# A change to a kernel

A Trainium2 kernel in raw Bass. Each change is traced through the code before it is run; then its result is given, and at the end why.

## The inputs

From the reference program:

~~~python
kernel_name = 'mk_flamingo_gated_d4_seqx_r8_4550b6'
~~~

The reference program's inputs, by name, type and shape:

~~~text
x: float32 [64, 64, 128]
ctx_1024: float32 [64, 64, 128]
fside_Bx16xSxS2_0: float32 [64, 16, 64, 64]
fside_SxS2_0: float32 [64, 64]
mask_Bx1xSxS2_ik1: int32 [64, 1, 64, 64]
mask_BxS2_bf0: bool [64, 64]
g_xattn: float32 [4]
g_ffn: float32 [4]
L0_xattn_Wq: float32 [128, 128]
L0_xattn_bq: float32 [128]
L0_xattn_Wk: float32 [128, 128]
L0_xattn_bk: float32 [128]
L0_xattn_Wv: float32 [128, 128]
L0_xattn_bv: float32 [128]
L0_xattn_Wo: float32 [128, 128]
L0_xattn_bo: float32 [128]
L0_ffn_Wg: float32 [128, 16]
L0_ffn_w1: float32 [16, 128, 512]
L0_ffn_w2: float32 [16, 512, 128]
L1_xattn_Wq: float32 [128, 128]
L1_xattn_bq: float32 [128]
L1_xattn_Wk: float32 [128, 128]
L1_xattn_bk: float32 [128]
L1_xattn_Wv: float32 [128, 128]
L1_xattn_bv: float32 [128]
L1_xattn_Wo: float32 [128, 128]
L1_xattn_bo: float32 [128]
L1_ffn_W_fc: float32 [512, 128]
L1_ffn_ln_w: float32 [512]
L1_ffn_ln_b: float32 [512]
L1_ffn_W_proj: float32 [128, 512]
L2_xattn_W: float32 [128, 128]
L2_xattn_b: float32 [128]
L2_ffn_gate_w: float32 [128, 8]
L2_ffn_gate_b: float32 [8]
L2_ffn_w1: float32 [8, 128, 512]
L2_ffn_b1: float32 [8, 512]
L2_ffn_w2: float32 [8, 512, 128]
L2_ffn_b2: float32 [8, 128]
L2_ffn_ln_g: float32 [128]
L2_ffn_ln_b: float32 [128]
L3_xattn_Wq: float32 [128, 512]
L3_xattn_Wkv: float32 [128, 1024]
L3_xattn_null_kv: float32 [2, 64]
L3_xattn_ln_q_g: float32 [512]
L3_xattn_ln_q_b: float32 [512]
L3_xattn_ln_out_g: float32 [512]
L3_xattn_ln_out_b: float32 [512]
L3_xattn_Wout: float32 [512, 128]
L3_ffn_Wr: float32 [128, 8]
L3_ffn_W1: float32 [8, 128, 512]
L3_ffn_W3: float32 [8, 128, 512]
L3_ffn_W2: float32 [8, 512, 128]
~~~

## The kernel

This version passes the check below. Parts that the changes do not touch are left out, as marked.

~~~python
from contextlib import ExitStack
import concourse.bass as bass
from concourse import mybir
F32 = mybir.dt.float32
BF16 = mybir.dt.bfloat16
I32 = mybir.dt.int32
U32 = mybir.dt.uint32
U8 = mybir.dt.uint8
ALU = mybir.AluOpType
ACT = mybir.ActivationFunctionType
AX = mybir.AxisListType
P = 128
B, S, D = 64, 64, 128
T = B * S
NT = T // P
H16, DH = 16, 8
HALF = H16 // 2
LN_EPS = 1e-5
UNROLL = 8
CHUNK = 256
# ... lines 21 to 30 left out
        sb = self.sb
# ... lines 32 to 37 left out
        self.ident = sb("ident", [P, P])
        self.ones = sb("ones", [1, P])
        self.gates = sb("gates", [P, 8])
        self.tables = {}
        for layer, slots, top in (("l0", T, 1), ("l2", 8 * L2_STRIDE + CHUNK, 2), ("l3", MAX_SLOTS, 2)):
            self.tables[layer, "in"] = nc.dram_tensor(f"{layer}_rows_in", (slots, ROW), F32).ap()
            self.tables[layer, "out"] = nc.dram_tensor(f"{layer}_rows_out", (top * T, D), F32).ap()
    def sb(self, name, shape, dt=F32):
        return self.ctx.enter_context(self.nc.sbuf_tensor(name, shape, dt))
# ... lines 47 to 56 left out
    def sb(self, name, shape, dt=F32):
        return self.ctx.enter_context(self.nc.sbuf_tensor(f"{self.name}_{name}", shape, dt))
    def ps(self, name, shape, dt=F32):
        return self.ctx.enter_context(self.nc.psum_tensor(f"{self.name}_{name}", shape, dt))
    def sem(self, name):
        self.sems.append(self.nc.alloc_semaphore(f"{self.name}_{name}"))
        return self.sems[-1]
def reused(eng, sem, value):
    if not isinstance(value, int) or value > 0:
        eng.wait_ge(sem, value)
def flat(ap):
    return ap.rearrange("b s d -> (b s) d")
def setup(nc, core, x_dram, ctx_dram, g_xattn, g_ffn):
    G = 4
    with Phase(nc, "setup") as ph:
        g_raw = ph.sb("g_raw", [P, 8])
        raw = ph.sb("raw", [P, 2, G, D])
        turned = [ph.ps(f"turned{k}", [P, G * P]) for k in range(2)]
        x_in, g_in, ctx_in = ph.sem("x_in"), ph.sem("g_in"), [ph.sem("ctx_in0"), ph.sem("ctx_in1")]
        filled, ident_done = ph.sem("filled"), ph.sem("ident_done")
        turned_ready, ctxT_done = ph.sem("turned_ready"), ph.sem("ctxT_done")
        summed, gates_done = ph.sem("summed"), ph.sem("gates_done")
        x_tiles = flat(x_dram).rearrange("(n p) d -> p n d", p=P)
        ctx_tiles = flat(ctx_dram).rearrange("(n p) d -> p n d", p=P)
        block = ph.ctx.enter_context(nc.Block())
        @block.sync
        def _(sp):
            sp.dma_start(raw[:, 0, :, :], ctx_tiles[:, 0:G, :]).then_inc(ctx_in[0], 16)
            sp.dma_start(core.x[:, :, :], x_tiles).then_inc(x_in, 16)
            sp.dma_start(g_raw[:, 0:4], g_xattn.rearrange("(a n) -> a n", a=1).broadcast_to([P, 4])).then_inc(g_in, 16)
            sp.dma_start(g_raw[:, 4:8], g_ffn.rearrange("(a n) -> a n", a=1).broadcast_to([P, 4])).then_inc(g_in, 16)
            for c in range(1, NT // G):
                if c >= 2:
                    sp.wait_ge(turned_ready, c - 1)
                sp.dma_start(raw[:, c % 2, :, :], ctx_tiles[:, c * G:(c + 1) * G, :]).then_inc(ctx_in[c % 2], 16)
        @block.gpsimd
        def _(pool):
            pool.memset(core.ident[:, :], 0.0).then_inc(filled, 1)
            pool.memset(core.ones[:, :], 1.0).then_inc(filled, 1)
            pool.wait_ge(filled, 2)
            pool.affine_select(out=core.ident[:, :], in_=core.ident[:, :], compare_op=ALU.not_equal, fill=1.0,
                               base=0, pattern=[[-1, P]], channel_multiplier=1).then_inc(ident_done, 1)
        @block.tensor
        def _(pe):
            pe.wait_ge(ident_done, 1)
            for c in range(NT // G):
                pe.wait_ge(ctx_in[c % 2], 16 * (c // 2 + 1))
                if c >= 2:
                    pe.wait_ge(ctxT_done, c - 1)
                for k in range(G):
                    last = nc.tensor.transpose(turned[c % 2][:, k * P:(k + 1) * P], raw[:, c % 2, k, :], core.ident[:, :])
                last.then_inc(turned_ready, 1)
        @block.scalar
        def _(act):
            act.wait_ge(g_in, 32)
            nc.scalar.activation(core.gates[:, :], g_raw[:, :], ACT.Tanh).then_inc(gates_done, 1)
            for c in range(NT // G):
                act.wait_ge(turned_ready, c + 1)
                nc.scalar.copy(core.ctxT[:, c * G * P:(c + 1) * G * P], turned[c % 2][:, :]).then_inc(ctxT_done, 1)
        @block.vector
        def _(dve):
            dve.wait_ge(x_in, 16)
            with dve.Fori(0, NT // UNROLL) as g:
                for j in range(UNROLL):
                    nc.vector.bn_stats(core.bn[:, g * UNROLL + j, :], core.x[:, g * UNROLL + j, :]).then_inc(summed, 1)
def statistics(nc, ph, core, name=""):
# ... lines 123 to 129 left out
        V = nc.vector
# ... lines 131 to 135 left out
        V.scalar_tensor_tensor(out=gap[:, :], in0=gap[:, :], scalar=0.25, in1=gap[:, :], op0=ALU.mult, op1=ALU.mult).then_inc(stepped, 1)
# ... lines 137 to 151 left out
        V.scalar_tensor_tensor(out=core.nmr[:, :], in0=core.mean[:, :], scalar=-1.0, in1=core.rstd[:, :], op0=ALU.mult, op1=ALU.mult
                               ).then_inc(nmr_ready, 1)
        dve.wait_ge(nmr_ready, 1)
    return on_vector, nmr_ready
def attention16(nc, core, name, gate, w_dram, b_dram, neg_steps, side=None, fills=(), routing=None):
    G = 4
    HG = H16 // G
    R = P // G
    SIDE = 4
    with Phase(nc, name) as ph:
        w = ph.sb("w", [P, 4, D])
        bias = ph.sb("bias", [P, 3])
        bo = ph.sb("bo", [P, D])
        shift = ph.sb("shift", [P, D])
        which = ph.sb("which", [P, H16])
        own = ph.sb("own", [P, HG])
        xn = ph.sb("xn", [P, 2, D])
        xnT = ph.sb("xnT", [P, P])
        qT = ph.sb("qT", [P, 2, 2, S])
        kT = ph.sb("kT", [P, 2, S])
# ... lines 172 to 177 stand in the diff
        rden = ph.sb("rden", [P, H16])
        o = ph.sb("o", [P, D])
        oT = ph.sb("oT", [P, P])
        neg = ph.sb("neg", [P, NT, S])
        ps_s = ph.ps("ps_s", [P, G, 512])
        ps_t = ph.ps("ps_t", [P, HALF, P])
# ... lines 184 to 186 left out
        ps_o, ps_oT, ps_y = ps_b[:, 0:18 * HALF], ps_b[:, 2 * P:3 * P], ps_b[:, 3 * P:4 * P]
        scored = ps_s[:, :, 0:HG * S]
        side_buf = ph.sb("side", [P, SIDE, G, HG * S]) if side is not None else None
# ... lines 190 to 198 left out
        ps_l = ps_t[:, 4:8, :].rearrange("p j k -> p (j k)")
# ... lines 200 to 210 left out
        block = ph.ctx.enter_context(nc.Block())
# ... lines 212 to 217 left out
        def _(sp):
# ... lines 219 to 228 left out
            for t in range(NT):
# ... lines 230 to 232 left out
                if 2 <= t < 2 + len(fill_parts):
                    part, width = fill_parts[t - 2]
# ... lines 235 to 242 left out
        def _(pool):
# ... lines 244 to 271 left out
            def shifted(t):
                if not is_tile(t):
                    return
                pool.wait_ge(s["shift_gated"], 1)
                pool.wait_ge(s["xn_ready"], t + 1)
                pool.tensor_tensor(core.x[:, t, :], core.x[:, t, :], shift[:, :], ALU.add).then_inc(s["x_shifted"], 1)
# ... lines 278 to 293 left out
        def _(pe):
# ... lines 295 to 305 left out
                nc.tensor.transpose(ps_x, xn[:, t % 2, :], core.ident[:, :]).then_inc(s["xnT_ps"], 1)
            def project(t, tv):
# ... lines 308 to 311 left out
                if is_tile(tv):
                    reused(pe, s["k_ready"], min(t, NT))
                    reused(pe, s["v_ready"], 2 * tv)
                    for b in range(2):
                        for h in range(2):
                            last = nc.tensor.matmul(ps_v[64 * h:64 * h + 64, b * D:(b + 1) * D],
                                                    core.ctxT[:, tv * P + b * S:tv * P + (b + 1) * S], w[:, 2, :], start=True, stop=True)
                if is_tile(t) or is_tile(tv):
                    last.then_inc(s["qkv_ps"], 1)
            def scores(t):
                if not is_tile(t):
# ... lines 323 to 329 stand in the diff
                        last = nc.tensor.matmul(ps_s[64 * b:64 * b + 64, g, 0:HG * S], qT[rows, t % 2, b, :],
                                                kbd[rows, t % 2, b, :, :], start=True, stop=True)
                last.then_inc(s["s_ps"], 1)
# ... lines 333 to 366 left out
                nc.tensor.matmul(ps_y, oT[:, :], w[:, 3, :], start=True, stop=True).then_inc(s["y_ps"], 1)
# ... lines 368 to 385 left out
        def _(act):
# ... lines 387 to 423 left out
            def turned(t):
                if not is_tile(t):
                    return
                for k in range(2):
                    act.wait_ge(s["pT_ps"], 2 * t + k + 1)
                    reused(act, s["o_ps"], t)
                    nc.scalar.copy(pT[:, 4 * k:4 * k + 4, :], ps_t[:, 4 * k:4 * k + 4, :]).then_inc(s["pT_ready"], 1)
# ... lines 431 to 448 left out
        def _(dve):
# ... lines 450 to 458 left out
            V.tensor_tensor(shift[:, :], ps_y, bo[:, :], ALU.add).then_inc(s["shift_ready"], 1)
            dve.wait_ge(s["which_ready"], 2)
            V.tensor_reduce(own[:, :], which[:, :].rearrange("p (g h) -> p h g", g=G), AX.X, ALU.add).then_inc(s["own_ready"], 1)
            dve.wait_ge(s["shift_ready"], 1)
            V.tensor_scalar(shift[:, :], shift[:, :], core.gates[:, gate:gate + 1], None, ALU.mult).then_inc(s["shift_gated"], 1)
            neg_vector(dve)
            def masked(t):
# ... lines 466 to 491 stand in the diff
                if not is_tile(t):
                    return
# ... lines 494 to 500 left out
            def residual(t):
                if not is_tile(t):
                    return
                dve.wait_ge(s["x_shifted"], t + 1)
                dve.wait_ge(s["y_ps"], t + 1)
                V.scalar_tensor_tensor(out=core.x[:, t, :], in0=ps_y, scalar=core.gates[:, gate:gate + 1],
                                       in1=core.x[:, t, :], op0=ALU.mult, op1=ALU.add).then_inc(s["x_ready"], 1)
            def summed(t):
# ... lines 509 to 525 left out
            if routing is None:
                summed(NT - 1)
# ... lines 528 to 541 stand in the diff
        setup(nc, core, a["x"], a["ctx_1024"], a["g_xattn"], a["g_ffn"])
        def neg_of_mask(ph, neg, ready):
            raw = ph.sb("mask_raw", [P, NT, S], I32)
            mask_in = ph.sem("mask_in")
# ... lines 546 to 553 left out
        with Phase(nc, "l0f") as ph:
# ... lines 555 to 557 left out
                        routing=(r, a["L0_ffn_Wg"], T // 16, 4))
            if stop > 1:
# ... lines 560 to 567 stand in the diff
        self.rows_in, self.rows_out = core.tables[layer, "in"], core.tables[layer, "out"]
        self.slot = ph.sb("slot", [P, top, NT], U32)
        self.weight = ph.sb("weight", [P, top, NT])
# ... lines 571 to 573 left out
class Router:
    QUAD = 4
    def __init__(self, nc, ph, core, r, wg_dram, stride, bg_dram=None, cap=None, clamp=None):
        self.nc, self.core, self.r = nc, core, r
        self.wg_dram, self.bg_dram, self.stride, self.cap, self.clamp = wg_dram, bg_dram, stride, cap, clamp
        E, top, Q = r.experts, r.top, self.QUAD
        sb = lambda name, shape, dt=F32: ph.sb(f"rt_{name}", shape, dt)
# ... lines 581 to 585 left out
        self.before, self.ones = sb("before", [P, P]), sb("ones", [P, P])
# ... lines 587 to 592 left out
        self.best, self.at = sb("best", [P, top, NT]), sb("at", [P, Q])
# ... lines 594 to 610 left out
        self.steps, self.pool_steps = 0, 0
    def is_quad(self, q):
        return 0 <= q < NT // self.QUAD
    def tiles(self, q):
# ... lines 615 to 647 left out
            pool.tensor_copy(self.starts[:, :], self.starts_i[:, :]).then_inc(s["filled"], 1)
# ... lines 649 to 656 left out
        V, core, at = self.nc.vector, self.core, self.tiles(q)
# ... lines 658 to 660 left out
        V.tensor_tensor(gap, even, odd, ALU.subtract).then_inc(self.s["step"], 1)
        V.tensor_tensor(spread, core.bn[:, at, 2], core.bn[:, at, 5], ALU.add).then_inc(self.s["step"], 1)
        self.steps += 2
        self._step(dve, V.tensor_tensor(mean, even, odd, ALU.add))
        V.scalar_tensor_tensor(out=gap, in0=gap, scalar=0.25, in1=gap, op0=ALU.mult, op1=ALU.mult).then_inc(self.s["step"], 1)
# ... lines 666 to 674 left out
        V.scalar_tensor_tensor(out=self.nmr[:, at], in0=mean, scalar=-0.5, in1=self.rstd[:, at], op0=ALU.mult, op1=ALU.mult
                               ).then_inc(self.s["stats_ready"], 1)
# ... lines 677 to 684 left out
        s, at = self.s, self.tiles(q)
# ... lines 686 to 695 left out
        at = self.tiles(q)
# ... lines 697 to 702 left out
        s, core, at = self.s, self.core, self.tiles(q)
        gap, spread, mean, veps, half, _ = (ap[:, :] for ap in self.small)
# ... lines 705 to 709 left out
        def step(ins):
            self.pool_steps += 1
            ins.then_inc(s["pool_step"], 1)
            pool.wait_ge(s["pool_step"], self.pool_steps)
# ... lines 714 to 730 left out
    def normalise(self, act, q):
        if not self.is_quad(q):
            return
        act.wait_ge(self.s["stats_ready"], q + 1)
        top = self.r.top
        for t in range(q * self.QUAD, (q + 1) * self.QUAD):
            self.nc.scalar.activation(self.rows[:, t, :, 0:D], self.core.x[:, t, :].unsqueeze(1).broadcast_to([P, top, D]), ACT.Identity,
                                      scale=self.rstd[:, t:t + 1], bias=self.nmr[:, t:t + 1]).then_inc(self.s["rows_ready"], 1)
# ... lines 739 to 744 left out
    def turn(self, pe, q, ps):
        if not self.is_quad(q):
            return
        pe.wait_ge(self.s["rows_ready"], (q + 1) * self.QUAD)
        reused(pe, self.s["turned_ready"], q)
        for g in range(self.QUAD):
            last = self.nc.tensor.transpose(ps[:, g * P:(g + 1) * P], self.rows[:, q * self.QUAD + g, 0, 0:D], self.core.ident[:, :])
        last.then_inc(self.s["turned_ps"], 1)
    def turned(self, act, q, ps):
        if not self.is_quad(q):
            return
        act.wait_ge(self.s["turned_ps"], q + 1)
        reused(act, self.s["lg_ps"], q)
        self.nc.scalar.copy(self.xT[:, :], ps[:, 0:self.QUAD * P]).then_inc(self.s["turned_ready"], 1)
    def logits(self, pe, q, ps):
        if not self.is_quad(q):
            return
        E = self.r.experts
        pe.wait_ge(self.s["wg_in"], 16 if self.bg_dram is None else 32)
        pe.wait_ge(self.s["turned_ready"], q + 1)
        reused(pe, self.s["lg_read"], q)
        reused(pe, self.s["pos_read"], q)
        for g in range(self.QUAD):
            last = self.nc.tensor.matmul(ps[:, g * E:(g + 1) * E], self.xT[:, g * P:(g + 1) * P], self.wg[:, :], start=True, stop=True)
        last.then_inc(self.s["lg_ps"], 1)
# ... lines 770 to 772 left out
        V, E, at, s = self.nc.vector, self.r.experts, self.tiles(q), self.s
# ... lines 774 to 789 left out
        V, E, at, s = self.nc.vector, self.r.experts, self.tiles(q), self.s
# ... lines 791 to 827 left out
    def positions(self, pe, q, ps):
        if not self.is_quad(q):
            return
        E, Q, s = self.r.experts, self.QUAD, self.s
        pe.wait_ge(s["consts"], 8 if self.cap is None else 9)
        pe.wait_ge(s["member_ready"], q + 1)
        reused(pe, s["pos_read"], q)
        out = ps[:, 0:Q * E].rearrange("p (t e) -> p t e", e=E)
        self.nc.tensor.matmul(out, self.before[:, :], self.members(q), start=True, stop=False)
        pe.wait_ge(s["running_ready"], Q * q + Q)
        self.nc.tensor.matmul(out, self.ones[:, :], self.running[:, q % 2, 0:Q, :], start=False, stop=True).then_inc(s["pos_ps"], 1)
# ... lines 839 to 841 left out
        V, E, Q, at, s, top = self.nc.vector, self.r.experts, self.QUAD, self.tiles(q), self.s, self.r.top
# ... lines 843 to 880 left out
        V, E, NC, s, r = self.nc.vector, self.r.experts, MAX_SLOTS // CHUNK, self.s, self.r
# ... lines 882 to 928 left out
        V = self.nc.vector
# ... lines 930 to 936 left out
        V, w = self.nc.vector, self.r.weight
# ... lines 938 to 943 left out
def experts(nc, core, name, r, sets, inner, w1_dram, w2_dram, act_func, w3_dram=None, b1_dram=None, b2_dram=None, dynamic=False):
    F = w1_dram.shape[2]
    FC = F // P
    A = CHUNK // P
    BUFS = 4 if inner == 1 else 2
# ... lines 949 to 959 left out
        hT = ph.sb("hT", [P, 2, FC, CHUNK])
# ... lines 961 to 964 left out
        ps_y = [ph.ps(f"ps_y{k}", [P, 512]) for k in range(A)]
        w_in = [ph.sem(f"w_in{k}") for k in range(BUFS)]
        rows_in = [ph.sem(f"rows_in{k}") for k in range(ROWS)]
        stored = [ph.sem("stored0"), ph.sem("stored1")]
        xT_ps, xT_ready, h_ps, h_ready = ph.sem("xT_ps"), ph.sem("xT_ready"), ph.sem("h_ps"), ph.sem("h_ready")
        paced = ph.sem("paced")
        s_ready, y_ps, y_ready, target_ready = ph.sem("s_ready"), ph.sem("y_ps"), ph.sem("y_ready"), ph.sem("target_ready")
# ... lines 972 to 974 left out
        block = ph.ctx.enter_context(nc.Block())
# ... lines 976 to 1020 left out
            def turn(u, c):
                pe.wait_ge(rows_in[c % ROWS], u * (16 * (STEP // ROWS)) + 16 * (c // ROWS + 1))
                reused(pe, xT_ready, u * STEP + c)
                for a in range(A):
                    last = nc.tensor.transpose(ps_x[:, a * P:(a + 1) * P], rows[:, c % ROWS, a, 0:D], core.ident[:, :])
                last.then_inc(xT_ps, 1)
# ... lines 1027 to 1116 left out
def combine(nc, core, name, r, norm=None, gate=None):
    top = r.top
    GROUP = 8
    NG = NT // GROUP
    with Phase(nc, name) as ph:
        got = ph.sb("got", [P, top, NT, D])
        lnp = ph.sb("lnp", [P, 2, D])
        lnp_in, scaled, normed = ph.sem("lnp_in"), ph.sem("scaled"), ph.sem("normed")
        rows_arrived = [ph.sem(f"rows_arrived{g}") for g in range(NG)]
        added, summed = ph.sem("added"), ph.sem("summed")
        root_on_vector, nmr_ready = statistics(nc, ph, core)
        block = ph.ctx.enter_context(nc.Block())
        @block.sync
        def _(sp):
            if norm is not None:
                for k in range(2):
                    sp.dma_start(lnp[:, k, :], norm[k].rearrange("(a n) -> a n", a=1).broadcast_to([P, D])).then_inc(lnp_in, 16)
            tiles = r.rows_out.rearrange("(k n p) d -> k p n d", k=top, p=P)
            for g in range(NG):
                for k in range(top):
                    part = slice(g * GROUP, (g + 1) * GROUP)
                    sp.dma_start(got[:, k, part, :], tiles[k, :, part, :]).then_inc(rows_arrived[g], 16)
        @block.scalar
        def _(act):
            pass
        @block.vector
        def _(dve):
# ... lines 1144 to 1153 left out
            for g in range(NG):
                dve.wait_ge(rows_arrived[g], 16 * top)
                tiles = range(g * GROUP, (g + 1) * GROUP)
# ... lines 1157 to 1192 left out
def ternary_ffn(nc, core, name, gate, wfcT_dram, wprojT_dram, ln_w, ln_b):
    F = wfcT_dram.shape[1]
    FC = F // P
    with Phase(nc, name) as ph:
        wfc = ph.sb("wfc", [P, F])
        wproj = ph.sb("wproj", [P, FC, D])
        pos = ph.sb("pos", [P, F])
        neg = ph.sb("neg", [P, F])
        q_fc = ph.sb("q_fc", [P, F])
        q_proj = ph.sb("q_proj", [P, FC, D])
# ... lines 1203 to 1209 stand in the diff
        half = ph.sb("half", [P, 1])
# ... lines 1211 to 1217 stand in the diff
        ve = ph.sb("ve", [P, 2, 1])
        rs = ph.sb("rs", [P, 2, 1])
        ps_x = [ph.ps(f"ps_x{k}", [P, P]) for k in range(2)]
# ... lines 1221 to 1228 stand in the diff
            def run(t, k):
# ... lines 1230 to 1243 stand in the diff
            sp.dma_start(wproj[:, :, :], wprojT_dram.rearrange("(f p) d -> p f d", p=P)).then_inc(s["w_in"], 16)
            sp.dma_start(lnw[:, :], ln_w).then_inc(s["w_in"], 16)
            sp.dma_start(lnb[:, :], ln_b).then_inc(s["w_in"], 16)
        @block.gpsimd
        def _(pool):
            pool.memset(ones[:, :], 1.0).then_inc(s["filled"], 1)
            pool.memset(half[:, :], -0.5).then_inc(s["filled"], 1)
            pool.wait_ge(s["filled"], 2)
# ... lines 1252 to 1262 stand in the diff
            pe.wait_ge(s["summed0"], 2)
# ... lines 1264 to 1272 stand in the diff
                reused(pe, s["xnT_ready"], t - 1)
                nc.tensor.transpose(ps_x[k][:, :], xn[:, k, :], core.ident[:, :]).then_inc(s["xnT_ps"], 1)
            @for_tile
            def hidden(t, k):
                pe.wait_ge(s["xnT_ready"], t + 1)
                reused(pe, s["h_ready"], t - 1)
# ... lines 1279 to 1302 stand in the diff
            def turned_x(t, k):
                act.wait_ge(s["xnT_ps"], t + 1)
                reused(act, s["h_ps"], t - 1)
                nc.scalar.copy(xnT[:, k, :], ps_x[k][:, :]).then_inc(s["xnT_ready"], 1)
# ... lines 1307 to 1325 stand in the diff
            root_on_vector(dve)
            dve.wait_ge(s["w_in"], 64)
            for k, w in enumerate((wfc[:, :], wproj[:, :, :].rearrange("p f d -> p (f d)"))):
                V.tensor_reduce(sums[:, k:k + 1], w, AX.X, ALU.add, apply_absolute_value=True).then_inc(s["summed0"], 1)
            dve.wait_ge(s["sums_ps"], 1)
            V.tensor_scalar(thr[:, 0:2], ps_y[0][:, 0:2], 1.0 / (P * F), 1e-6, ALU.mult, ALU.add).then_inc(s["signs"], 1)
            dve.wait_ge(s["signs"], 1)
            V.tensor_scalar(thr[:, 2:4], thr[:, 0:2], -0.5, None, ALU.mult).then_inc(s["signs"], 1)
            dve.wait_ge(s["signs"], 2)
            V.tensor_scalar(thr[:, 0:2], thr[:, 0:2], 0.5, None, ALU.mult).then_inc(s["signs"], 1)
            dve.wait_ge(s["signs"], 3)
            for k, (w, q) in enumerate(((wfc[:, :], q_fc[:, :]), (wproj[:, :, :].rearrange("p f d -> p (f d)"), q_proj[:, :, :].rearrange("p f d -> p (f d)")))):
                n = 3 + 2 * k
                reused(dve, s["quantised"], k)
                V.tensor_scalar(pos[:, :], w, thr[:, k:k + 1], None, ALU.is_gt).then_inc(s["signs"], 1)
                V.tensor_scalar(neg[:, :], w, thr[:, 2 + k:3 + k], None, ALU.is_lt).then_inc(s["signs"], 1)
                dve.wait_ge(s["signs"], n + 2)
# ... lines 1343 to 1350 stand in the diff
                V.tensor_scalar(xn[:, k, :], core.x[:, t, :], core.mean[:, bass.ts(t, 1)], core.rstd[:, bass.ts(t, 1)],
                                ALU.subtract, ALU.mult).then_inc(s["xn_ready"], 1)
            @for_tile
            def variance(t, k):
                dve.wait_ge(s["h_ready"], t + 1)
                V.bn_stats(bn[:, k, :], h[:, k, :]).then_inc(s["bn_ready"], 1)
                dve.wait_ge(s["w_in"], 64)
                dve.wait_ge(s["bn_ready"], t + 1)
                V.bn_aggr(mv[:, k, :], bn[:, k, :]).then_inc(s["mv_ready"], 1)
# ... lines 1360 to 1383 stand in the diff
    CX = 4
    with Phase(nc, name) as ph:
# ... lines 1386 to 1388 left out
        neg = ph.sb("neg", [P, NT, P])
        across = ph.sb("across", [P, P])
        yp = ph.sb("yp", [P, 2, G * P])
# ... lines 1392 to 1395 left out
        s1 = ph.sb("s1", [P, G, P])
# ... lines 1397 to 1402 left out
        ps_c, ps_x, ps_p, ps_s, ps_t, ps_o = (ph.ps(n, [P, G * P]) for n in ("ps_c", "ps_x", "ps_p", "ps_s", "ps_t", "ps_o"))
        ps_r, ps_l = ph.ps("ps_r", [P, G * P]), ph.ps("ps_l", [P, 512])
        router = Router(nc, ph, core, r, gate_w, L2_STRIDE, bg_dram=gate_b)
# ... lines 1406 to 1409 left out
        block = ph.ctx.enter_context(nc.Block())
        def is_step(c):
            return 0 <= c < NSTEP
        @block.sync
        def _(sp):
            sp.dma_start(wT[:, :], wT_dram).then_inc(s["w_in"], 16)
            sp.dma_start(b[:, :], b_dram.rearrange("(r a) -> r a", a=1)).then_inc(s["w_in"], 16)
            src = pad_dram.rearrange("(a b) k -> a (b k)", a=1)
            sp.dma_start(pad[:, :, :, :].rearrange("p b n k -> p (b n k)"), src.broadcast_to([P, NT * P])).then_inc(s["pad_in"], 16)
            ctx_tiles = flat(ctx_dram).rearrange("(n p) d -> p n d", p=P)
            for k in range(CX):
                part = slice(k * NT // CX, (k + 1) * NT // CX)
                sp.dma_start(cx[:, part, :], ctx_tiles[:, part, :]).then_inc(cx_in[k], 16)
            router.load(sp)
            router.fill_tails(sp)
        @block.gpsimd
        def _(pool):
# ... lines 1427 to 1441 left out
        def _(pe):
# ... lines 1443 to 1447 left out
                nc.tensor.matmul(ps_c[:, :], wT[:, :], core.ctxT[:, c * G * P:(c + 1) * G * P], start=True, stop=True).then_inc(s["c_ps"], 1)
# ... lines 1449 to 1462 left out
            def scores(c):
# ... lines 1464 to 1468 left out
                for g in range(G):
                    at = slice(g * P, (g + 1) * P)
# ... lines 1471 to 1480 left out
            def values(c):
# ... lines 1482 to 1485 left out
                reused(pe, s["x_ready"], c * G)
                for g in range(G):
                    at = slice(g * P, (g + 1) * P)
                    last = nc.tensor.matmul(ps_o[:, at], pT[:, at], cx[:, c * G + g, :], start=True, stop=True)
# ... lines 1490 to 1503 stand in the diff
            nc.scalar.preload_act_table(ACT.Exp)
            act.wait_ge(s["w_in"], 32)
            def turned_x(c):
                if not is_step(c):
                    return
                act.wait_ge(s["xnT_ps"], c + 1)
                reused(act, s["p_ps"], c)
                nc.scalar.copy(xnT[:, :], ps_x[:, :]).then_inc(s["xnT_ready"], 1)
            def projected(c):
                if not is_step(c):
                    return
# ... lines 1515 to 1520 stand in the diff
                act.wait_ge(s["max_ready"], c + 1)
                reused(act, s["pT_ps"], c)
# ... lines 1523 to 1526 left out
            def turned(c):
                if not is_step(c):
                    return
                act.wait_ge(s["pT_ps"], c + 1)
# ... lines 1531 to 1554 stand in the diff
                for k in range(2):
                    V.scalar_tensor_tensor(out=neg[:, :, k * S:(k + 1) * S], in0=pad[:, k, :, :], scalar=MASKED,
                                           in1=across[:, k * S:(k + 1) * S].unsqueeze(1).broadcast_to([P, NT, S]),
# ... lines 1558 to 1568 left out
            def residual(c):
# ... lines 1570 to 1577 left out
                for g in range(G):
                    t = c * G + g
                    V.scalar_tensor_tensor(out=core.x[:, t, :], in0=ps_o[:, g * P:(g + 1) * P], scalar=rgate[:, g:g + 1],
                                           in1=core.x[:, t, :], op0=ALU.mult, op1=ALU.add).then_inc(s["x_ready"], 1)
                for g in range(G):
                    t = c * G + g
                    dve.wait_ge(s["x_ready"], t + 1)
# ... lines 1585 to 1599 stand in the diff
def linear_attention(nc, core, name, gate, wq_dram, wkv_dram, null_kv, lnq_g, lnq_b, lno_g, lno_b, wout_dram, r, wr_dram, cap, route_gate):
    HD = 64
    H = 8
    I = H * HD
    J = I // P
    E1 = HD + 1
    AHEAD = 4
    with Phase(nc, name) as ph:
# ... lines 1608 to 1615 left out
        w_out = ph.sb("w_out", [P, J, D])
# ... lines 1617 to 1619 left out
        ones = ph.sb("ones", [P, P])
        shift = ph.sb("shift", [P, D])
# ... lines 1622 to 1630 left out
        root = ph.sb("root", [P, NT + AHEAD, 2])
# ... lines 1632 to 1651 left out
        ps_q, ps_kv, ps_t = (ph.ps(n, [P, I]) for n in ("ps_q", "ps_kv", "ps_t"))
# ... lines 1653 to 1655 left out
        ps_x, ps_y, ps_m = ps_q[:, 0:P], ps_ym[:, 0:D], ps_ym[:, D:2 * D]
# ... lines 1657 to 1665 left out
        block = ph.ctx.enter_context(nc.Block())
        W_DMAS = 11
        router = Router(nc, ph, core, r, wr_dram, cap, cap=cap, clamp=1e4)
        ps_l = ps_ym[:, 2 * D:2 * D + 64]
# ... lines 1670 to 1728 left out
            def shifted(t):
                if not is_tile(t):
                    return
                pool.wait_ge(s["xn_ready"], t + 1)
                pool.tensor_tensor(core.x[:, t, :], core.x[:, t, :], shift[:, :], ALU.add).then_inc(s["x_shifted"], 1)
# ... lines 1734 to 1773 left out
                nc.tensor.transpose(ps_x, xn[:, t % 4, :], core.ident[:, :]).then_inc(s["xnT_ps"], 1)
# ... lines 1775 to 1963 left out
        def _(dve):
# ... lines 1965 to 1979 left out
            V.tensor_copy(shift[:, :], ps_ym[:, 0:D]).then_inc(s["shift_ready"], 1)
# ... lines 1981 to 2015 left out
                V.tensor_scalar(var[:, t, 0:1], qsq[:, t:t + 1], 0.0, LN_EPS, ALU.max, ALU.add).then_inc(s["ve_ready"], 1)
# ... lines 2017 to 2070 left out
            def residual(t):
                if not is_tile(t):
                    return
                dve.wait_ge(s["y_ps"], t + 1)
                dve.wait_ge(s["roots_ready"], t + AHEAD + 1)
                dve.wait_ge(s["x_shifted"], t + 1)
                V.scalar_tensor_tensor(out=core.x[:, t, :], in0=ps_y, scalar=root[:, t + AHEAD, 1:2], in1=core.x[:, t, :],
                                       op0=ALU.mult, op1=ALU.add).then_inc(s["x_ready"], 1)
            def summed(t):
# ... lines 2080 to 2083 left out
            for i in range(-6, NT + 9):
# ... lines 2085 to 2100 left out
                summed(i - 1)
                router.choose(dve, quad(i - 4))
                router.aggregate(dve, i - 1, s["summed"])
# ... lines 2104 to 2110 stand in the diff
        neg_in = ph.sem("neg_in")
        halved = ph.sem("halved")
# ... lines 2113 to 2145 left out
    with Phase(nc, "l3f") as ph:
        r = Routing(ph, core, "l3", 2, 8)
        linear_attention(nc, core, "l3a", 3, a["L3_xattn_Wq"], a["L3_xattn_Wkv"], a["L3_xattn_null_kv"], a["L3_xattn_ln_q_g"],
                         a["L3_xattn_ln_q_b"], a["L3_xattn_ln_out_g"], a["L3_xattn_ln_out_b"], a["L3_xattn_Wout"],
                         r, a["L3_ffn_Wr"], -(-T * 2 * 5 // (8 * 4)), 7)
# ... lines 2151 to 2157 stand in the diff
    "L1_xattn_Wq": lambda a: a.T,
    "L1_xattn_Wk": lambda a: a.T,
# ... lines 2160 to 2190 left out
~~~

## The check

Each version is built for the chip and then run in the instruction-level simulator with its race detector on. The run must end, and the outputs must be finite and agree with the reference within bounds. A version can fail by a data race, a semaphore race, a deadlock, NaN or inf, wrong values, a read of memory that it has not written, or a refusal by the build. The simulator fills memory that was never written with NaN and refuses most reads of bytes that still belong to an earlier tile.

## Change 1, to the kernel above

~~~diff
--- before.py
+++ after.py
@@ -172,6 +172,7 @@
         kbd = ph.sb("kbd", [P, 2, 2, HG, S])
         vbd = ph.sb("vbd", [P, 2, 2, HALF, 2, DH + 1])
         mx = ph.sb("mx", [P, H16])
+        s1 = ph.sb("s1", [P, G, HG * S])
         s2 = ph.sb("s2", [P, H16, S])
         p = ph.sb("p", [P, H16, S])
         pT = ph.sb("pT", [P, HALF, P])
@@ -323,7 +324,7 @@
                     return
                 pe.wait_ge(s["q_ready"], t + 1)
                 pe.wait_ge(s["kbd_ready"], t + 1)
-                reused(pe, s["s2_ready"], t)
+                reused(pe, s["masked"], t)
                 for g in range(G):
                     rows = slice(R * g, R * g + R)
                     for b in range(2):
@@ -466,26 +467,26 @@
                 if not is_tile(t):
                     return
                 dve.wait_ge(s["s_ps"], t + 1)
+                reused(dve, s["s2_ready"], t)
                 if side is None:
-                    at = scored.rearrange("p g (h k) -> p g h k", k=S)
-                    V.tensor_tensor(at, at, neg[:, t, :].unsqueeze(1).unsqueeze(1).broadcast_to([P, G, HG, S]), ALU.add
-                                    ).then_inc(s["masked"], 1)
+                    V.tensor_tensor(s1[:, :, :].rearrange("p g (h k) -> p g h k", k=S), scored.rearrange("p g (h k) -> p g h k", k=S),
+                                    neg[:, t, :].unsqueeze(1).unsqueeze(1).broadcast_to([P, G, HG, S]), ALU.add).then_inc(s["masked"], 1)
                 else:
                     dve.wait_ge(s["side_ready"], t + 1)
-                    V.scalar_tensor_tensor(out=scored, in0=side_buf[:, t % SIDE, :, :], scalar=2.0, in1=scored,
+                    V.scalar_tensor_tensor(out=s1[:, :, :], in0=side_buf[:, t % SIDE, :, :], scalar=2.0, in1=scored,
                                            op0=ALU.mult, op1=ALU.add).then_inc(s["masked"], 1)
             def maximum(t):
                 if not is_tile(t):
                     return
                 dve.wait_ge(s["masked"], t + 1)
-                V.tensor_reduce(mx[:, :].rearrange("p (g h) -> p g h", g=G), scored.rearrange("p g (h k) -> p g h k", k=S), AX.X, ALU.max
+                V.tensor_reduce(mx[:, :].rearrange("p (g h) -> p g h", g=G), s1[:, :, :].rearrange("p g (h k) -> p g h k", k=S), AX.X, ALU.max
                                 ).then_inc(s["max_ready"], 1)
             def centred(t):
                 if not is_tile(t):
                     return
                 dve.wait_ge(s["max_ready"], t + 1)
                 reused(dve, s["p_ready"], t)
-                V.tensor_tensor(s2[:, :, :].rearrange("p (g h) k -> p g h k", g=G), scored.rearrange("p g (h k) -> p g h k", k=S),
+                V.tensor_tensor(s2[:, :, :].rearrange("p (g h) k -> p g h k", g=G), s1[:, :, :].rearrange("p g (h k) -> p g h k", k=S),
                                 mx[:, :].rearrange("p (g h) -> p g h", g=G).unsqueeze(3).broadcast_to([P, G, HG, S]), ALU.subtract
                                 ).then_inc(s["s2_ready"], 1)
             def outputs(t):
@@ -528,14 +529,47 @@
             if routing is not None:
                 router.differences(dve)
                 router.single_weights(dve, route_gate)
-def store_x(nc, core, out):
-    with Phase(nc, "store") as ph:
-        stored = ph.sem("stored")
+def combine_and_store(nc, core, name, r, out):
+    GROUP = 4
+    NG = NT // GROUP
+    with Phase(nc, name) as ph:
+        got = ph.sb("got", [P, 2, NT, D])
+        part = ph.sb("part", [P, NT, D])
+        rows_arrived = [ph.sem(f"rows_arrived{g}") for g in range(NG)]
+        scaled, added, x_ready, stored = ph.sem("scaled"), ph.sem("added"), ph.sem("x_ready"), ph.sem("stored")
         block = ph.ctx.enter_context(nc.Block())
         @block.sync
         def _(sp):
-            sp.dma_start(flat(out).rearrange("(n p) d -> p n d", p=P), core.x[:, :, :]).then_inc(stored, 16)
-            sp.wait_ge(stored, 16)
+            tiles = r.rows_out.rearrange("(k n p) d -> k p n d", k=2, p=P)
+            for g in range(NG):
+                at = slice(g * GROUP, (g + 1) * GROUP)
+                for k in (1, 0):
+                    sp.dma_start(got[:, k, at, :], tiles[k, :, at, :]).then_inc(rows_arrived[g], 16)
+            x_tiles = flat(out).rearrange("(n p) d -> p n d", p=P)
+            for g in range(NG):
+                at = slice(g * GROUP, (g + 1) * GROUP)
+                sp.wait_ge(x_ready, (g + 1) * GROUP)
+                sp.dma_start(x_tiles[:, at, :], core.x[:, at, :]).then_inc(stored, 16)
+            sp.wait_ge(stored, 16 * NG)
+        @block.scalar
+        def _(act):
+            for t in range(NT):
+                if t % GROUP == 0:
+                    act.wait_ge(rows_arrived[t // GROUP], 32)
+                nc.scalar.activation(part[:, t, :], got[:, 1, t, :], ACT.Copy, scale=r.weight[:, 1, t:t + 1]).then_inc(scaled, 1)
+        @block.gpsimd
+        def _(pool):
+            for t in range(NT):
+                pool.wait_ge(scaled, t + 1)
+                pool.tensor_tensor(core.x[:, t, :], core.x[:, t, :], part[:, t, :], ALU.add).then_inc(added, 1)
+        @block.vector
+        def _(dve):
+            for t in range(NT):
+                if t % GROUP == 0:
+                    dve.wait_ge(rows_arrived[t // GROUP], 32)
+                dve.wait_ge(added, t + 1)
+                nc.vector.scalar_tensor_tensor(out=core.x[:, t, :], in0=got[:, 0, t, :], scalar=r.weight[:, 0, t:t + 1], in1=core.x[:, t, :],
+                                               op0=ALU.mult, op1=ALU.add).then_inc(x_ready, 1)
 def build(nc, a, out, stop):
     with ExitStack() as ctx:
         core = Core(nc, ctx)
@@ -560,8 +594,7 @@
                 experts(nc, core, "l0e", r, 16, 1, a["L0_ffn_w1"], a["L0_ffn_w2"], ACT.Relu)
                 combine(nc, core, "l0c", r)
         if stop > 2:
-            build_rest(nc, core, a, stop)
-        store_x(nc, core, out)
+            build_rest(nc, core, a, out, stop)
 class Routing:
     def __init__(self, ph, core, layer, top, experts):
         self.top, self.experts = top, experts
@@ -1203,7 +1236,7 @@
         w_out = ph.sb("w_out", [P, FC, D])
         lnw = ph.sb("lnw", [P, FC])
         lnb = ph.sb("lnb", [P, FC])
-        shift = ph.sb("shift", [1, D])
+        shift = ph.sb("shift", [P, D])
         sums = ph.sb("sums", [P, 2])
         thr = ph.sb("thr", [P, 4])
         ones = ph.sb("ones", [P, P])
@@ -1211,7 +1244,6 @@
         xn = ph.sb("xn", [P, 2, D])
         xnT = ph.sb("xnT", [P, 2, P])
         h = ph.sb("h", [P, 2, F])
-        hn = ph.sb("hn", [P, 2, F])
         hT = ph.sb("hT", [P, 2, F])
         bn = ph.sb("bn", [P, 2, 6])
         mv = ph.sb("mv", [P, 2, 2])
@@ -1221,8 +1253,8 @@
         ps_h = [ph.ps(f"ps_h{k}", [P, F]) for k in range(2)]
         ps_t = [ph.ps(f"ps_t{k}", [P, F]) for k in range(2)]
         ps_y = [ph.ps(f"ps_y{k}", [P, D]) for k in range(2)]
-        s = {n: ph.sem(n) for n in ("w_in filled summed0 sums_ps signs quantised shift_ps shift_ready xn_ready xnT_ps xnT_ready h_ps "
-                                    "h_ready bn_ready mv_ready ve_ready rs_ready hn_ready hT_ps hT_ready y_ps x_ready summed").split()}
+        s = {n: ph.sem(n) for n in ("w_in filled summed0 sums_ps signs quantised shift_ps shift_ready gated col_ps folded x_shifted xn_ready xnT_ps xnT_ready h_ps "
+                                    "h_ready bn_ready mv_ready ve_ready rs_ready hT_ps hT_ready y_ps x_ready summed").split()}
         root_on_vector, nmr_ready = statistics(nc, ph, core)
         block = ph.ctx.enter_context(nc.Block())
         def for_tile(part):
@@ -1230,14 +1262,6 @@
                 if not isinstance(t, int) or 0 <= t < NT:
                     part(t, k)
             return run
-        def steps(eng, step):
-            for t in range(-3, 4):
-                step(t, t % 2)
-            with eng.Fori(2, NT // 2 - 2) as u:
-                step(u * 2, 0)
-                step(u * 2 + 1, 1)
-            for t in range(NT - 4, NT + 1):
-                step(t, t % 2)
         @block.sync
         def _(sp):
             sp.dma_start(wfc[:, :], wfcT_dram).then_inc(s["w_in"], 16)
@@ -1252,11 +1276,16 @@
             @for_tile
             def root(t, k):
                 pool.wait_ge(s["ve_ready"], t + 1)
-                reused(pool, s["hn_ready"], t - 1)
+                reused(pool, s["x_ready"], t - 1)
                 pool.tensor_tensor(rs[:, k, :], ve[:, k, :], half[:, :], ALU.pow).then_inc(s["rs_ready"], 1)
-            def step(t, k):
-                root(t + 2, k)
-            steps(pool, step)
+            @for_tile
+            def shifted(t, k):
+                pool.wait_ge(s["shift_ready"], 1)
+                pool.wait_ge(s["xn_ready"], t + 1)
+                pool.tensor_tensor(core.x[:, t, :], core.x[:, t, :], shift[:, :], ALU.add).then_inc(s["x_shifted"], 1)
+            for t in range(-3, NT + 1):
+                root(t + 2, t % 2)
+                shifted(t + 2, t % 2)
         @block.tensor
         def _(pe):
             pe.wait_ge(s["filled"], 2)
@@ -1264,9 +1293,14 @@
             nc.tensor.matmul(ps_y[0][:, 0:2], ones[:, :], sums[:, :], start=True, stop=True).then_inc(s["sums_ps"], 1)
             pe.wait_ge(s["quantised"], 3)
             for f in range(FC):
-                last = nc.tensor.matmul(ps_y[0][0:1, 0:D], lnb[:, f:f + 1], q_proj[:, f, :], start=(f == 0), stop=(f == FC - 1))
+                last = nc.tensor.matmul(ps_y[0][:, 0:D], lnb[:, f:f + 1].broadcast_to([P, P]), q_proj[:, f, :], start=(f == 0), stop=(f == FC - 1))
             last.then_inc(s["shift_ps"], 1)
+            pe.wait_ge(s["gated"], 1)
+            for f in range(FC):
+                last = nc.tensor.matmul(ps_y[1][:, 0:D], ones[:, :], w_out[:, f, :], start=(f == 0), stop=(f == FC - 1))
+            last.then_inc(s["col_ps"], 1)
             pe.wait_ge(s["shift_ready"], 1)
+            pe.wait_ge(s["folded"], 1)
             @for_tile
             def turn_x(t, k):
                 pe.wait_ge(s["xn_ready"], t + 1)
@@ -1279,24 +1313,24 @@
                 nc.tensor.matmul(ps_h[k][:, :], xnT[:, k, :], q_fc[:, :], start=True, stop=True).then_inc(s["h_ps"], 1)
             @for_tile
             def turn_h(t, k):
-                pe.wait_ge(s["hn_ready"], t + 1)
+                pe.wait_ge(s["h_ready"], t + 1)
                 reused(pe, s["hT_ready"], t - 1)
                 for f in range(FC):
-                    last = nc.tensor.transpose(ps_t[k][:, f * P:(f + 1) * P], hn[:, k, f * P:(f + 1) * P], core.ident[:, :])
+                    last = nc.tensor.transpose(ps_t[k][:, f * P:(f + 1) * P], h[:, k, f * P:(f + 1) * P], core.ident[:, :])
                 last.then_inc(s["hT_ps"], 1)
             @for_tile
             def project(t, k):
                 pe.wait_ge(s["hT_ready"], t + 1)
                 reused(pe, s["x_ready"], t - 1)
                 for f in range(FC):
-                    nc.tensor.matmul(ps_y[k][:, :], hT[:, k, f * P:(f + 1) * P], w_out[:, f, :], start=(f == 0), stop=False)
-                nc.tensor.matmul(ps_y[k][:, :], core.ones[:, :], shift[:, :], start=False, stop=True).then_inc(s["y_ps"], 1)
-            def step(t, k):
+                    last = nc.tensor.matmul(ps_y[k][:, :], hT[:, k, f * P:(f + 1) * P], w_out[:, f, :], start=(f == 0), stop=(f == FC - 1))
+                last.then_inc(s["y_ps"], 1)
+            for t in range(-3, NT + 1):
+                k = t % 2
                 turn_x(t + 2, k)
                 turn_h(t, k)
                 hidden(t + 2, k)
                 project(t, k)
-            steps(pe, step)
         @block.scalar
         def _(act):
             @for_tile
@@ -1307,19 +1341,20 @@
             @for_tile
             def hidden(t, k):
                 act.wait_ge(s["h_ps"], t + 1)
-                reused(act, s["hn_ready"], t - 1)
+                reused(act, s["hT_ps"], t - 1)
+                reused(act, s["bn_ready"], t - 1)
                 nc.scalar.activation(h[:, k, :], ps_h[k][:, :], ACT.Gelu).then_inc(s["h_ready"], 1)
             @for_tile
             def turned_h(t, k):
                 act.wait_ge(s["hT_ps"], t + 1)
                 reused(act, s["y_ps"], t - 1)
                 nc.scalar.copy(hT[:, k, :], ps_t[k][:, :]).then_inc(s["hT_ready"], 1)
-            def step(t, k):
+            nc.scalar.preload_act_table(ACT.Gelu)
+            for t in range(-3, NT + 1):
+                k = t % 2
                 turned_x(t + 2, k)
                 turned_h(t, k)
                 hidden(t + 2, k)
-            nc.scalar.preload_act_table(ACT.Gelu)
-            steps(act, step)
         @block.vector
         def _(dve):
             V = nc.vector
@@ -1343,8 +1378,14 @@
                 V.tensor_tensor(q, pos[:, :], neg[:, :], ALU.subtract).then_inc(s["quantised"], 1)
             dve.wait_ge(s["quantised"], 2)
             V.tensor_tensor(w_out[:, :, :], q_proj[:, :, :], lnw[:, :].unsqueeze(2).broadcast_to([P, FC, D]), ALU.mult).then_inc(s["quantised"], 1)
+            dve.wait_ge(s["quantised"], 3)
+            V.tensor_scalar(w_out[:, :, :], w_out[:, :, :], core.gates[:, gate:gate + 1], None, ALU.mult).then_inc(s["gated"], 1)
             dve.wait_ge(s["shift_ps"], 1)
-            V.tensor_copy(shift[:, :], ps_y[0][0:1, 0:D]).then_inc(s["shift_ready"], 1)
+            V.tensor_scalar(shift[:, :], ps_y[0][:, 0:D], core.gates[:, gate:gate + 1], None, ALU.mult).then_inc(s["shift_ready"], 1)
+            dve.wait_ge(s["col_ps"], 1)
+            dve.wait_ge(s["gated"], 1)
+            V.scalar_tensor_tensor(out=w_out[:, :, :], in0=ps_y[1][:, 0:D].unsqueeze(1).broadcast_to([P, FC, D]), scalar=-1.0 / F, in1=w_out[:, :, :],
+                                   op0=ALU.mult, op1=ALU.add).then_inc(s["folded"], 1)
             @for_tile
             def normalise(t, k):
                 reused(dve, s["xnT_ps"], t - 1)
@@ -1360,24 +1401,19 @@
                 dve.wait_ge(s["mv_ready"], t + 1)
                 V.tensor_scalar(ve[:, k, :], mv[:, k, 1:2], LN_EPS, None, ALU.add).then_inc(s["ve_ready"], 1)
             @for_tile
-            def inner(t, k):
-                dve.wait_ge(s["rs_ready"], t + 1)
-                reused(dve, s["hT_ps"], t - 1)
-                V.tensor_scalar(hn[:, k, :], h[:, k, :], mv[:, k, 0:1], rs[:, k, :], ALU.subtract, ALU.mult).then_inc(s["hn_ready"], 1)
-            @for_tile
             def residual(t, k):
                 dve.wait_ge(s["y_ps"], t + 1)
-                V.scalar_tensor_tensor(out=core.x[:, t, :], in0=ps_y[k][:, :], scalar=core.gates[:, gate:gate + 1],
+                dve.wait_ge(s["rs_ready"], t + 1)
+                dve.wait_ge(s["x_shifted"], t + 1)
+                V.scalar_tensor_tensor(out=core.x[:, t, :], in0=ps_y[k][:, :], scalar=rs[:, k, :],
                                        in1=core.x[:, t, :], op0=ALU.mult, op1=ALU.add).then_inc(s["x_ready"], 1)
                 dve.wait_ge(s["x_ready"], t + 1)
                 dve.wait_ge(s["w_in"], 64)
                 V.bn_stats(core.bn[:, t, :], core.x[:, t, :]).then_inc(s["summed"], 1)
-            def step(t, k):
-                inner(t + 1, 1 - k)
-                normalise(t + 3, 1 - k)
-                residual(t - 1, 1 - k)
-                variance(t + 2, k)
-            steps(dve, step)
+            for t in range(-3, NT + 1):
+                normalise(t + 3, (t + 1) % 2)
+                residual(t - 1, (t - 1) % 2)
+                variance(t + 2, t % 2)
 def attention1(nc, core, name, gate, wT_dram, b_dram, ctx_dram, pad_dram, r, gate_w, gate_b, temp):
     G = 4
     NSTEP = NT // G
@@ -1490,14 +1526,14 @@
                 last.then_inc(s["o_ps"], 1)
             for i in range(-3, NSTEP + 2):
                 scores(i + 1)
-                router.turn(pe, i - 1, ps_r)
                 project_context(i + 3)
+                router.positions(pe, i - 2, ps_l[:, 256:512])
                 turn_p(i)
                 turn_x(i + 2)
-                router.logits(pe, i - 1, ps_l)
                 values(i)
                 project(i + 2)
-                router.positions(pe, i - 1, ps_l[:, 256:512])
+                router.logits(pe, i - 1, ps_l)
+                router.turn(pe, i, ps_r)
             router.totals(pe, ps_l[:, 256:512])
         @block.scalar
         def _(act):
@@ -1515,6 +1551,12 @@
                 act.wait_ge(s["p_ps"], c + 1)
                 reused(act, s["s_ps"], c - 1)
                 nc.scalar.activation(xp[:, c % 2, :], ps_p[:, :], ACT.Relu, bias=b[:, :]).then_inc(s["xp_ready"], 1)
+            def context(c):
+                if not is_step(c):
+                    return
+                act.wait_ge(s["c_ps"], c + 1)
+                reused(act, s["s_ps"], c - 1)
+                nc.scalar.activation(yp[:, c % 2, :], ps_c[:, :], ACT.Relu, bias=b[:, :]).then_inc(s["yp_ready"], 1)
             def exponent(c):
                 if not is_step(c):
                     return
@@ -1531,24 +1573,18 @@
                 reused(act, s["o_ps"], c)
                 nc.scalar.copy(pT[:, :], ps_t[:, :]).then_inc(s["pT_ready"], 1)
             for i in range(-3, NSTEP + 2):
-                router.turned(act, i - 1, ps_r)
                 turned(i)
                 turned_x(i + 2)
                 exponent(i + 1)
                 projected(i + 2)
+                context(i + 3)
                 router.normalise(act, i)
+                router.turned(act, i, ps_r)
             router.exponents(act, temp)
         @block.vector
         def _(dve):
             V = nc.vector
             root_on_vector(dve)
-            def context(c):
-                if not is_step(c):
-                    return
-                dve.wait_ge(s["w_in"], 32)
-                dve.wait_ge(s["c_ps"], c + 1)
-                reused(dve, s["s_ps"], c - 1)
-                V.tensor_scalar(yp[:, c % 2, :], ps_c[:, :], b[:, :], 0.0, ALU.add, ALU.max).then_inc(s["yp_ready"], 1)
             def masks():
                 dve.wait_ge(s["pad_in"], 16)
                 dve.wait_ge(s["across_ready"], 2)
@@ -1585,15 +1621,14 @@
                     V.bn_stats(core.bn[:, t, :], core.x[:, t, :]).then_inc(s["summed"], 1)
             for i in range(-3, NSTEP + 2):
                 softmax(i + 1)
-                context(i + 3)
                 if i == -2:
                     masks()
+                router.slots(dve, i - 2, ps_l[:, 256:512])
+                residual(i)
+                router.statistics(dve, i, s["summed"])
                 router.read(dve, i - 1, ps_l)
-                residual(i)
                 router.choose(dve, i - 1)
                 router.prefix(dve, i - 1)
-                router.statistics(dve, i, s["summed"])
-                router.slots(dve, i - 1, ps_l[:, 256:512])
             router.gaps(dve)
             router.allot(dve, ps_l[:, 256:512])
             router.weights(dve, 0.0, None)
@@ -2104,7 +2139,7 @@
                 router.offsets(dve, quad(i - 2))
             router.gaps(dve)
             router.weights(dve, 1e-12, route_gate)
-def build_rest(nc, core, a, stop):
+def build_rest(nc, core, a, out, stop):
     def neg_of_side(ph, neg, ready):
         pad = ph.sb("pad", [P, NT, S], U8)
         side = ph.sb("side_mask", [P, S])
@@ -2151,7 +2186,7 @@
         if stop <= 7:
             return
         experts(nc, core, "l3e", r, 8, MAX_SLOTS // CHUNK // 8, a["L3_ffn_W1"], a["L3_ffn_W2"], ACT.Silu, w3_dram=a["L3_ffn_W3"])
-        combine(nc, core, "l3c", r)
+        combine_and_store(nc, core, "l3c", r, out)
 LAYOUT = {
     "fside_Bx16xSxS2_0": lambda a: a.transpose(0, 2, 1, 3),
     "mask_BxS2_bf0": lambda a: a.reshape(-1, 2, a.shape[1]).transpose(1, 0, 2).reshape(2, -1),
~~~

### Trace

**1. Hunks in diff order.**
- attention16: new SBUF `s1` [P,4,256] fp32, 4 KiB per partition. `masked` writes it, `maximum` and `centred` read it. PE `scores` now waits on `masked`.
- `store_x` is replaced by `combine_and_store`, with `got`, `part`, 8 `rows_arrived`, `scaled`, `added`, `x_ready` and `stored`.
- `build` and `build_rest` pass `out`.
- ternary_ffn: `shift` becomes [P,D], `hn` is removed, and semaphores `gated`, `col_ps`, `folded`, `x_shifted` are new. `steps` becomes a plain unrolled loop.
- Its Pool gains `shifted`. Its PE gains a column-sum matmul into `ps_y[1]`. Its DVE loses `inner`, and `residual` scales by `rs`.
- attention1: `context` moves from DVE to ACT, and the router calls are reordered.
- The last call becomes `combine_and_store`.

**2. `s1` in attention16.** Can `masked(t)` overwrite `s1` while tile t-1 is read? It waits `reused(dve, s["s2_ready"], t)`. At t=1 that needs `centred(0)` complete, and `centred(0)` itself waited for `max_ready` 1. At t=31 it needs 31. PE `scores(1)` waits `masked` 1, after which no printed DVE line reads tile 0's scores from PSUM. Each DVE operation has one PSUM tensor input (`scored`) beside SBUF `neg` or `side_buf`, within the Trainium skill's PSUM limit. Left-out lines decide what shares columns 256:512 of those banks. The SBUF total cannot be formed.

**3. `combine_and_store`.** Each `rows_arrived[g]` receives two DMAs and is waited at 32, the full count of both. For t=0, ACT writes `part[:,0,:]` and `scaled` is 1; Pool waits 1, adds and raises `added`; DVE waits `added` 1, then writes x and raises `x_ready`. The store of group 0 waits 4, and group 7 waits 32. `stored` is waited at 128 = 16*8, so partial sums decide nothing. `got` takes 32 KiB and `part` 16 KiB. The layout `(k n p)` matches `combine`. Rows dropped by capacity depend on left-out lines.

**4. Ternary setup algebra.** Does folding keep the layer norm? The new weight is gate·W minus colsum/F, so h times it gives h·W minus mean·colsum. Multiplying by `rs` gives the normalised term, and `shift` carries gate·(lnb·q). The `ones` matmul over FC chunks sums all F rows. `lnb[:, f:f+1].broadcast_to([P, P])` puts the same bias row on all 128 output partitions. The values agree.

**5. Ternary setup order.** DVE waits `quantised` 3, scales `w_out` and raises `gated`. PE waits it, writes `ps_y[1]` and raises `col_ps`. DVE waits that, rewrites `w_out` and raises `folded`, and PE waits `folded` before any `project`. DVE meanwhile reads `ps_y[0]`, a separate bank, after `shift_ps`. No overlap remains.

**6. x in ternary.** Pool `shifted(t)` waits `xn_ready` t+1, hence after `normalise(t)` has read x. `residual(t)` waits `x_shifted` t+1. The accesses to x are ordered.

**7. h, bn, hT.** ACT `hidden(t)` waits `hT_ps` t-1 and `bn_ready` t-1. For t=2 both need 1, so the transpose and `bn_stats` of tile 0 have finished with `h[:,0]`. `mv` now stays on DVE alone. `rs[:,k]` is rewritten by `root(t)` only after `x_ready` t-1, so `residual(t-2)` has read it.

**8. ve.** The writer is `V.tensor_scalar(ve[:, k, :], mv[:, k, 1:2], LN_EPS, ...)` in DVE `variance(t)`. The reader is Pool `tensor_tensor(rs[:, k, :], ve[:, k, :], half[:, :], ALU.pow)` in `root(t)`. There are two slots. What makes `variance(t+2)` wait for `root(t)`?

Formerly `inner(t + 1)` ran earlier in the same DVE step and waited `rs_ready` t+2, which covered `root(t)`. That block is removed. `variance` waits only `h_ready`, `w_in`, `bn_ready` and `mv_ready`.

First trips now:
- DVE step t=-2 runs `variance(0)`, writing `ve[:,0]`.
- Step t=-1 runs `variance(1)`.
- Step t=0 runs `normalise(3)`, a skipped `residual(-1)`, then `variance(2)`, writing `ve[:,0]` again.

No DVE line up to there waits on any Pool semaphore of this loop. Pool `root(0)` reads `ve[:,0]` after `ve_ready` 1, with nothing forcing it to finish before `variance(2)`.

**9. Does a chain through ACT or PE close it?** `variance(2)` waits `h_ready` 3, from ACT `hidden(2)`, which needs `h_ps` 3, `hT_ps` 1 and `bn_ready` 1. PE `hidden(2)` needs `xnT_ready` 3, and `turn_x(2)` needs `xn_ready` 3. Those come from DVE, PE and ACT; none waits `rs_ready` or `x_shifted`. The first waiters on either are in `residual(0)`, at DVE step 1.

Middle trip t=10: `residual(9)` waits `rs_ready` 10 and `x_shifted` 10, meaning `root(9)` and `shifted(9)` are done. `variance(12)` then writes `ve[:,0]`, whose reader `root(10)` is the next Pool instruction after `shifted(9)`. PE `project(10)` waits `x_ready` 9, which is `residual(8)`, older still.

At the end, t=29: `variance(31)` writes `ve[:,1]` after `rs_ready` 29, while `root(29)` needs 30. The write after read is unordered on every tile from 2 on. Engines order across each other only through semaphores, as the Trainium skill's architecture page says.

**10. Ternary deadlock.** `root(u)` waits `residual(u-2)`, which needs `project(u-2)`, `root(u-2)` and `shifted(u-2)`, all earlier in their queues. No cycle appears.

**11. attention1.** At step i PE runs `positions(i-2)`, needing `member_ready` and `running_ready` from DVE step i-1. DVE `slots(i-2)` follows, and PE `logits(i-1)` waits `pos_read` i-1, which it supplies. `turn(i)` waits rows normalised after `statistics(i)`, which follows `residual(i)` and needs `values(i)`, earlier on PE. For the last quad, 7, `turn` is at i=7, `logits` at 8, `positions` and `slots` at 9, the final step. ACT `context(i+3)` waits `s_ps` i+2 from `scores(i+1)`, first in PE's step. No cycle is seen; the inner waits of `read` and `slots` are left out.

**12. Weighing.** The fault found is the lost `rs_ready` wait protecting `ve`: Pool read against DVE write, first at `root(0)` and `variance(2)`. Timing often lets the small Pool operation finish first, so values may stay right, but no semaphore path orders the pair and a race detector should report it. All other traced places close or rest on left-out lines. The forecast is a data race in the ternary layer.

Verdict before the run: it fails with a data race (chance of passing: 20 in 100).

### Result

The version failed with a data race.

~~~text
RaceCondition: Single-core race (core 0)
WRITE(l1f_ve) without proper synchronization with prior op READ(l1f_ve) which is Pool instruction #405, but this WRITE is only synchronized with Pool instructions through #404.
Prior Instruction I-9821 :  PL TensorTensor wait:S[l1f_ve_ready]>=1 out=[dt.float32@l1f_rs_set:[[2, 128], [1, 1]]] in=[dt.float32@l1f_ve_set:[[2, 128], [1, 1]], dt.float32@l1f_half_set:[[1, 128], [1, 1]]] op=AluOpType.pow  update:S[l1f_rs_ready]++1
Current Instruction I-10998 : DVE TensorScalarPtr wait:S[l1f_mv_ready]>=3 out=[dt.float32@l1f_ve_set:[[2, 128], [1, 1]]] in=[dt.float32@l1f_mv_set+1:[[4, 128], [1, 1]], 0.00001] op0=AluOpType.add reverse0=False op1=AluOpType.bypass reverse1=False apply_transpose=False is_tensor_scalar_addr=False is_scalar_tensor_tensor=False is_tensor_tensor_scan=False negate_second_output=False  update:S[l1f_ve_ready]++1
~~~

## Trying a fix

Steps 8 and 9 found this fault: Pool #405 is `root(0)` reading `ve[:,0]` under `ve_ready` 1. The unordered write, under `mv_ready` 3, is `variance(2)`. A repair must make `variance(t)` wait for `root(t-2)`, meaning `rs_ready` t-1, directly before the `ve` write.

~~~diff
--- before.py
+++ after.py
@@ -1400,4 +1400,5 @@
                 V.bn_aggr(mv[:, k, :], bn[:, k, :]).then_inc(s["mv_ready"], 1)
                 dve.wait_ge(s["mv_ready"], t + 1)
+                reused(dve, s["rs_ready"], t - 1)
                 V.tensor_scalar(ve[:, k, :], mv[:, k, 1:2], LN_EPS, None, ALU.add).then_inc(s["ve_ready"], 1)
             @for_tile
~~~

At t=2 the wait asks for one `rs_ready`, raised by `root(0)`; at t=31 it asks for 30, raised by `root(29)`. No cycle forms: `root(t-2)` needs `variance(t-2)` and `residual(t-4)`, and the `shifted` calls ahead of it need `normalise` calls, all earlier on DVE. No memory is added. The remaining risk is a later fault in the reordered router of attention1 or in `combine_and_store`, where left-out lines matter. Chance of passing: 82 in 100.

The patched version passed the check.

The run confirms that the wait on `rs_ready` orders the `ve` write behind its read; the patched version was not run on a chip. The patch cures the fault and keeps every part of the change. It gives up one overlap: DVE cannot write the variance of tile t before Pool has finished `root(t-2)`. The reordered attention1 and `combine_and_store` passed only as parts of the whole version. The words "must" and "directly" before the patch are too strict: the same wait earlier in that DVE step would serve, and so would a third slot of `ve`, since `residual(t-3)`, ahead of `variance(t)` on DVE, already waits for `root(t-3)` (neither was run).

## Why change 1 failed

The deciding rule comes from the Trainium skill's architecture page: engines synchronise only through semaphores, so a slot of `ve` may be rewritten only where a semaphore wait, direct or through a chain, orders the write after Pool's last read of that slot.

Before the change that wait stood in `inner(t, k)`, ahead of `variance` in the same DVE step. It moved to `residual(t, k)`, which handles tile t-1 in a step whose `variance` handles tile t+2, and so came too late.

A chip is exposed too. If Pool lags, `root(0)` reads tile 2's variance and scales tile 0 wrongly (not run).

The trace in hindsight. The forecast of a data race in the ternary layer was right. Steps 8 and 9 decided it, and both hold: step 8 found the wait that left with `inner`, and step 9 showed that no path through ACT or PE replaces it. The result settles the question asked in step 8. It does not settle the attention1 and `combine_and_store` steps by itself, but the patched version keeps those changes and passed. Steps 2, 3 and 11 leaned partly on left-out lines: what shares the score banks, dropped rows, and the inner waits of `read` and `slots`. Step 12 named no second fault, and the patched version showed none.

To carry over. When a change deletes a stage or moves its wait later in an engine's loop, list every buffer slot whose reuse that wait also protected. Recount for the first reuse and a middle trip whether another wait, direct or through a chain, still covers the other engine's last use of the slot.
